# A change to a kernel

A Trainium2 kernel in raw Bass. Each change is traced through the code before it is run; then its result is given, and at the end why.

## The inputs

From the reference program:

~~~python
kernel_name = 'mk_gnn_preln_d4_gnn_r32_c6fd5d'
~~~

The reference program's inputs, by name, type and shape:

~~~text
x: float32 [3125, 64]
src: int32 [103125]
dst: int32 [103125]
edge_attr_64: float32 [103125, 64]
edge_attr_64_n2: float32 [103125, 64]
edge_type_8: int32 [103125]
edge_weight: float32 [103125]
L0_gnn_W_self: float32 [2, 64, 64]
L0_gnn_W_neigh: float32 [2, 64, 64]
L0_gnn_b_neigh: float32 [2, 64]
L1_gnn_a_mu0: float32 [64]
L1_gnn_a_ls0: float32 [64]
L1_gnn_a_mu1: float32 [64]
L1_gnn_a_ls1: float32 [64]
L1_gnn_W0: float32 [64, 64]
L1_gnn_b0: float32 [64]
L1_gnn_W1: float32 [64, 64]
L1_gnn_b1: float32 [64]
L2_gnn_W1l: float32 [64, 320]
L2_gnn_b1l: float32 [320]
L2_gnn_W1r: float32 [64, 320]
L2_gnn_b1r: float32 [320]
L2_gnn_att1: float32 [5, 64]
L2_gnn_bias1: float32 [64]
L2_gnn_W2l: float32 [64, 320]
L2_gnn_b2l: float32 [320]
L2_gnn_W2r: float32 [64, 320]
L2_gnn_b2r: float32 [320]
L2_gnn_att2: float32 [5, 64]
L2_gnn_bias2: float32 [64]
L2_gnn_Wfc: float32 [64, 64]
L2_gnn_bfc: float32 [64]
L3_gnn_W1: float32 [8, 64, 64]
L3_gnn_Q1: float32 [8, 64, 4]
L3_gnn_K1: float32 [8, 64, 4]
L3_gnn_b1: float32 [64]
L3_gnn_W2: float32 [8, 64, 64]
L3_gnn_Q2: float32 [8, 64, 4]
L3_gnn_K2: float32 [8, 64, 4]
L3_gnn_b2: float32 [64]
~~~

## The kernel

This version passes the check below. Parts that the changes do not touch are left out, as marked.

~~~python
import concourse.bass as bass
from concourse import mybir
from concourse.alu_op_type import AluOpType as ALU
from contextlib import ExitStack
F32 = mybir.dt.float32
BF16 = mybir.dt.bfloat16
I32 = mybir.dt.int32
ACT = mybir.ActivationFunctionType
AX = mybir.AxisListType.X
P = 128
N = 3125
E = 103125
D = 64
BN = 125
# ... lines 15 to 18 left out
NS = NT * P
# ... lines 20 to 22 left out
U = K * HALF
TURNS = NCH // U
# ... lines 25 to 30 left out
BANK = 512
R = 8
HA = 5
HR = 4
# ... lines 35 to 37 left out
SLOPE = 0.2
FAR = -1e30
SRC, SRC_TYPE, DLOC, WEIGHT, SRC_LO, SRC_HI, TYPE, SRC_FIFTH = range(8)
assert NCH * C >= E + NB * C and NCH % U == 0 and NS >= NCH
def build(nc, io, out):
    ctx = ExitStack()
    with ctx:
        phase = [0]
        def sb(name, shape, dt=F32, stack=ctx, side=None):
            return stack.enter_context(nc.sbuf_tensor(f"{name}_{phase[0]}", shape, dt, side=side))
        def pb(name, shape, dt=F32, stack=ctx):
            return stack.enter_context(nc.psum_tensor(f"{name}_{phase[0]}", shape, dt))
        def sem(name):
            return ctx.enter_context(nc.semaphore(name))
# ... lines 52 to 56 left out
        xl_table = nc.dram_tensor("xl_table", [N, HA * D + HA], F32, kind="Internal").ap()
# ... lines 58 to 60 left out
        stash_a = nc.dram_tensor("stash_a", [NG, P, HALF * (HA * D + HA)], F32, kind="Internal").ap()
# ... lines 62 to 71 left out
        att_bc = sb("att_bc", [P, 2, HA * D])
        w2 = sb("w2", [D + 1, 4, HA * D])
# ... lines 74 to 92 left out
        def link(ins):
            steps[0] += 1
            ins.then_inc(dve_step, 1)
            nc.vector.wait_ge(dve_step, steps[0])
# ... lines 97 to 117 left out
            def at(self, n):
                return self.base + self.credit + n
# ... lines 120 to 129 left out
        def norm(act, dve, part_of, st_tiles, scale=None):
# ... lines 131 to 139 left out
            link(v.tensor_tensor(cen[:, :, :], X[:, :, :], mean[:, :].unsqueeze(2).to_broadcast([BN, NB, D]), ALU.subtract))
# ... lines 141 to 147 left out
            for g in range(NB // NW):
                some = slice(NW * g, NW * (g + 1))
                v.scalar_tensor_tensor(H[:, some, :], cen[:, some, :], 0.0, var[:, some].unsqueeze(2).to_broadcast([BN, NW, D]),
# ... lines 151 to 158 left out
        with st:
# ... lines 160 to 199 left out
            ps_cnt = pb("ps_cnt", [P, BANK], F32, st)
            ps_row = pb("ps_row", [P, BANK], F32, st)
            ps_turn = pb("ps_turn", [P, 2, 2 * BANK], F32, st)
            with nc.Block() as block:
                @block.sync
                def _(sp):
# ... lines 206 to 217 left out
                    for n in range(2):
                        sp.dma_start(att_bc[:, n, :], io[f"L2_gnn_att{n + 1}"].rearrange("h f -> (h f)").partition_broadcast(P)).then_inc(s_x, 16)
# ... lines 220 to 245 left out
                def _(pool):
# ... lines 247 to 254 left out
                    for t in range(NT):
                        pool.indirect_dma_start(got[:, t, :, :].rearrange("p c a -> p (c a)"), None, meta,
                                                bass.IndirectOffsetOnAxis(e0i[:, t:t + 1], 0)).then_inc(s_got, 16)
# ... lines 258 to 289 left out
                def _(dve):
# ... lines 291 to 315 left out
                    link(v.tensor_tensor(cmp[:, :, :], cid[:, :].unsqueeze(2).to_broadcast([P, NT, NB]),
                                         cs[:, :].unsqueeze(1).to_broadcast([P, NT, NB]), ALU.is_ge))
                    link(v.tensor_reduce(be[:, 0, :], cmp[:, :, :], AX, ALU.add))
                    link(v.tensor_scalar(be[:, 0, :], be[:, 0, :], -1.0, None, ALU.add))
                    link(v.tensor_tensor(prod[:, :, :], cmp[:, :, :], dpad[:, :].unsqueeze(1).to_broadcast([P, NT, NB]), ALU.mult))
                    link(v.tensor_reduce(padc[:, :], prod[:, :, :], AX, ALU.add))
                    link(v.tensor_tensor(prod[:, :, :], cmp[:, :, :], nb[:, :].unsqueeze(1).to_broadcast([P, NT, NB]), ALU.mult))
# ... lines 323 to 328 left out
                    for b in range(PER, NB, PER):
                        link(v.tensor_scalar(later[:, :], be[:, 0, :], float(b), float(BANK - PER * (D + 1)), ALU.is_ge, ALU.mult))
# ... lines 331 to 425 left out
        chunk_done = Counted("chunks_done", U)
# ... lines 427 to 429 left out
        dest_made = Counted("dest_rows_made")
        z_made = Counted("z_made", 16)
# ... lines 432 to 438 left out
        def blocks_of(chunk, n, row=None, most=NB - 1):
            return nc.values_load_multi_w_load_instructions(
                (rows[0:1, 0, :] if row is None else row)[:, bass.ds(chunk, n)], engines=[mybir.EngineType.PE], min_val=0, max_val=most,
# ... lines 442 to 444 left out
        def chunks_free(engine, i, k):
            engine.wait_ge(chunk_done.sem, chunk_done.at((i - 1) * U + HALF * (k + 1)))
# ... lines 447 to 450 left out
        def keep_index(act, IDX, index, i, k):
            nc.scalar.activation(IDX[:, k, :], index[:, bass.ds(i * U + HALF * k, HALF)], ACT.Copy).then_inc(index_kept.sem, 1)
        def gather_loop(pool, G, width, table, IDX, free, count=HALF):
            with pool.Fori(0, TURNS) as i:
                for k in range(K):
# ... lines 456 to 459 left out
                    for q in range(count):
                        pool.indirect_dma_start(G[:, HALF * k + q, 0:width], None, table,
                                                bass.IndirectOffsetOnAxis(IDX[:, k, q:q + 1], 0)
                                                ).then_inc(gathered[k].sem, 16)
        def make_onehots(S, i, k, pos):
            return nc.vector.tensor_tensor(
                S[:, group_of(k), :], pos[:, 0:BN].unsqueeze(1).to_broadcast([P, HALF, BN]),
                dloc[:, bass.ds(i * U + HALF * k, HALF)].unsqueeze(2).to_broadcast([P, HALF, BN]), ALU.is_equal)
        def load_onehots(sp, S, i, k):
            sp.dma_start(S[:, group_of(k), :].rearrange("p c d -> p (c d)"),
                         onehots_dram[bass.ds(K * i + k, 1), :, :].rearrange("o p r -> (o p) r")).then_inc(onehots_in[k].sem, 16)
        def zero_sums(ps, zero, banks):
            for k in range(banks):
                nc.tensor.matmul(ps[:, k * BANK:(k + 1) * BANK], zero[:, 0:P], zero[:, :], start=True, stop=True)
        def sum_chunk(ps_sum, S, j, M, width, at):
            return nc.tensor.matmul(ps_sum[0:BN, bass.ds(at, width)], S[:, j, :], M,
# ... lines 476 to 487 left out
        def dense(cat, k, pieces, take, before=None, after=None, sp_program=None, between=None, act_between=None, also=None, slices=None):
            phase[0] += 1
            es = ExitStack()
            with es:
                catT = sb("catT", [P, 2, P], F32, es)
                ps_t = pb("ps_t", [P, 2, BANK], F32, es)
                ps_o = pb("ps_o", [P, 2, 2, BANK], F32, es)
# ... lines 495 to 558 left out
        def bcn(ap):
            return ap.unsqueeze(1).to_broadcast([BN, NB, D])
        def bcd(ap):
            return ap.unsqueeze(2).to_broadcast([BN, NB, D])
# ... lines 563 to 582 left out
        def load_low_row(sp, LR, i, k, fetch=FETCH):
            sp.wait_ge(low_made.sem, low_made.at(K * (i - 1) + k + 1))
            sp.dma_start(LR[0:BN, k, :], low_rows[bass.ds(K * i + k, 1), HALF - fetch:HALF, :].rearrange("o q c -> (o q c)").partition_broadcast(BN)
# ... lines 586 to 598 left out
        def make_low_onehots(dve, LR, OT, HI, ids, i, k, fetch=FETCH, fifths=None):
# ... lines 600 to 602 left out
            v.tensor_tensor(OT[0:BN, k, :, :, :], LR[0:BN, k, :].rearrange("p (g e) -> p g e", e=P).unsqueeze(2).to_broadcast([BN, fetch, FIVE, P]),
                            ids[0:BN, 0:FIVE].unsqueeze(1).unsqueeze(3).to_broadcast([BN, fetch, FIVE, P]), ALU.is_equal).then_inc(low_made.sem, 1)
            v.tensor_tensor(HI[:, k, :, :], pos[:, 0:FIVE].unsqueeze(1).to_broadcast([P, fetch, FIVE]),
                            (fifth_all if fifths is None else fifths)[:, bass.ds(i * U + HALF * k + HALF - fetch, fetch)].unsqueeze(2).to_broadcast([P, fetch, FIVE]),
                            ALU.is_equal).then_inc(high_made.sem, 1)
        def pick_rows(dve, HI, BR, ps_G, G, i, k, fetch=FETCH, rows_of=None):
# ... lines 609 to 611 left out
            if rows_of is None:
                chunks_free(dve, i, k)
                dest = G[:, HALF * k + HALF - fetch:HALF * (k + 1), :]
# ... lines 615 to 617 left out
            for g in range(fetch):
                dve.wait_ge(row_picked.sem, row_picked.at(fetch * n + g - 1))
                dve.wait_ge(bank_made.sem, bank_made.at(fetch * n + g + 1))
                v.tensor_tensor(BR[:, (fetch * k + g) % 2, :, :], ps_G[:, (fetch * k + g) % 2, 0:D * FIVE].rearrange("p (f b) -> p f b", b=FIVE),
                                HI[:, k, g, :].unsqueeze(1).to_broadcast([P, D, FIVE]), ALU.mult).then_inc(bank_picked.sem, 1)
# ... lines 623 to 632 left out
        def weighted_sums(CAT, inv_deg, has, hist):
            phase[0] += 1
            es = ExitStack()
            with es:
                IDX = sb("index", [P, K, HALF], I32, es)
                W = sb("weights", [P, K, HALF], F32, es)
                G = sb("gathered_rows", [P, U, D], F32, es)
                M = sb("messages", [P, U, D + 1], F32, es)
                S = sb("onehots", [P, U, BN], F32, es)
                if hist:
                    Lo = sb("onehots_low", [P, U, BN], BF16, es)
                    Hi = sb("onehots_high", [P, U, NB], BF16, es)
                else:
                    SN = sb("onehots_narrow", [P, U, BN], BF16, es)
                    ST = sb("onehots_turned", [P, U, P], BF16, es)
                zero = sb("zero_bank", [P, BANK], F32, es)
# ... lines 649 to 655 left out
                ps_G = pb("ps_G", [P, 2, BANK], F32, es)
                ps_sum = pb("ps_sum", [P, 4 * BANK], F32, es)
                ps_hist = pb("ps_hist", [P, BANK], F32, es) if hist else None
                ids = pb("ps_ids", [P, BANK], F32, es)
                ps_pos = ids[:, FIVE:FIVE + P]
                ps_T = pb("ps_T", [P, HALF, P], BF16, es) if not hist else None
                ready, finished, placed = (once(x) for x in ("set_up", "loop_over", "places_loaded"))
                with nc.Block() as block:
# ... lines 664 to 675 left out
                    def _(pool):
                        gather_loop(pool, G, D, node_table, IDX, chunks_free, HALF - FETCH)
                    @block.scalar
                    def _(act):
                        for k in range(K):
                            keep_index(act, IDX, src_all, 0, k)
                        with act.Fori(0, TURNS) as i:
                            for k in range(K):
                                n = K * i + k
                                if hist:
                                    act.wait_ge(onehot_made.sem, onehot_made.at(n + 1))
                                    act.dma_start(onehots_dram[bass.ds(n, 1), :, :].rearrange("o p r -> (o p) r"),
                                                  S[:, group_of(k), :].rearrange("p c d -> p (c d)")).then_inc(stashed[k].sem, 16)
                                else:
# ... lines 690 to 695 left out
                                    act.dma_start(turned_dram[bass.ds(n, 1), :, :].rearrange("o p r -> (o p) r"),
                                                  ST[0:BN, group_of(k), :].rearrange("p c s -> p (c s)")).then_inc(stashed[k].sem, 16)
                                nc.scalar.activation(W[:, k, :], weight_all[:, bass.ds(i * U + HALF * k, HALF)], ACT.Copy).then_inc(weights_kept.sem, 1)
# ... lines 699 to 701 left out
                                for q in range(HALF):
                                    last = nc.scalar.activation(M[:, HALF * k + q, 0:D], G[:, HALF * k + q, :], ACT.Copy,
# ... lines 704 to 707 left out
                    def _(dve):
# ... lines 709 to 716 left out
                        pick_rows(dve, HI, BR, ps_G, G, 0, 0)
                        def turn(i, last_turn):
                            for k in range(K):
                                if hist:
                                    chunks_free(dve, i, k)
                                    dve.wait_ge(stashed[k].sem, stashed[k].at(16 * i))
                                    for tile, field, w in ((Lo, low_all, BN), (Hi, high_all, NB)):
                                        v.tensor_tensor(tile[:, group_of(k), :],
                                                        ps_pos[:, 0:w].unsqueeze(1).to_broadcast([P, HALF, w]),
                                                        field[:, bass.ds(i * U + HALF * k, HALF)].unsqueeze(2).to_broadcast([P, HALF, w]), ALU.is_equal)
# ... lines 727 to 729 left out
                                if not (last_turn and k == K - 1):
                                    pick_rows(dve, HI, BR, ps_G, G, i, k + 1)
# ... lines 732 to 736 left out
                        banks = [(slice(b, min(b + PER, NB)), ps_sum[0:BN, b // PER * BANK:b // PER * BANK + (min(b + PER, NB) - b) * (D + 1)]
# ... lines 738 to 747 left out
                        for some, ps in banks:
                            last = v.tensor_tensor(CAT[:, some, D:2 * D], ps[:, :, 0:D],
                                                   inv_deg[:, some].unsqueeze(2).to_broadcast([BN, ps.shape[1], D]), ALU.mult)
                        link(last)
                    @block.tensor
                    def _(pe):
# ... lines 754 to 762 left out
                        def turn(i, last_turn):
                            for k in range(K):
                                n = K * i + k
                                if k % 2 == 0:
                                    at = blocks_of(i * U + HALF * k, PAIR, places[0:1, :], (NB - 1) * (D + 1) + (NB - 1) // PER * (BANK - PER * (D + 1)))
# ... lines 768 to 792 left out
                        else:
                            nc.tensor.matmul(ps_sum[:, 3 * BANK + 3 * P:4 * BANK], zero[:, 0:P], zero[:, 0:P], start=False, stop=True,
# ... lines 795 to 804 left out
        def attribute_sums(AGG, attr, mu, spread, norm_in):
            phase[0] += 1
            es = ExitStack()
            with es:
                IDX = sb("index", [P, K, HALF], I32, es)
                G = sb("gathered_rows", [P, U, D], F32, es)
                A = sb("attributes", [P, U, D], F32, es)
                M = sb("messages", [P, U, D], F32, es)
                S = sb("onehots", [P, U, BN], F32, es)
                zero = sb("zero_bank", [P, BANK], F32, es)
# ... lines 815 to 820 left out
                ps_G = pb("ps_G", [P, 2, BANK], F32, es)
                ps_sum = pb("ps_sum", [P, 4 * BANK], F32, es)
                ps_A = pb("ps_A", [P, HALF, D], F32, es)
                ps_c = pb("ps_c", [P, BANK], F32, es)
                ids = ps_c[:, 2 * D:2 * D + FIVE]
                ready, finished = (once(x) for x in ("set_up", "loop_over"))
                with nc.Block() as block:
                    def load_attributes(queue, engine, i, k, q):
                        first = nc.values_load_multi_w_load_instructions(
                            rows[0:1, 1, bass.ds(i * U + HALF * k + q, 4)], engines=[engine],
                            min_val=0, max_val=E - 1, skip_runtime_bounds_check_because="clipped to E - 1")[1]
                        for r in range(4):
                            queue.dma_start(A[:, HALF * k + q + r, :], attr[bass.ds(first[r], C), :]).then_inc(attr_loaded[k].sem, 16)
# ... lines 834 to 850 left out
                    def _(pool):
                        gather_loop(pool, G, D, node_table, IDX, chunks_free, HALF - FETCH)
                    @block.vector
                    def _(dve):
# ... lines 855 to 862 left out
                        pick_rows(dve, HI, BR, ps_G, G, 0, 0)
                        def turn(i, last_turn):
                            for k in range(K):
                                n = K * i + k
                                dve.wait_ge(attr_loaded[k].sem, attr_loaded[k].at(16 * HALF * (i + 1)))
                                v.tensor_tensor(A[:, group_of(k), :], A[:, group_of(k), :], ps_c[:, 0:D].unsqueeze(1).to_broadcast([P, HALF, D]),
# ... lines 869 to 871 left out
                                v.tensor_tensor(ps_A[:, :, :], A[:, group_of(k), :], ps_c[:, D:2 * D].unsqueeze(1).to_broadcast([P, HALF, D]),
# ... lines 873 to 876 left out
                                v.tensor_tensor(M[:, group_of(k), :], G[:, group_of(k), :], ps_A[:, :, :], ALU.mult).then_inc(msg_made.sem, 1)
                                if not (last_turn and k >= K - 2):
                                    make_low_onehots(dve, LR, OT, HI, ids, i, k + 2)
                                if not (last_turn and k == K - 1):
                                    pick_rows(dve, HI, BR, ps_G, G, i, k + 1)
# ... lines 882 to 887 left out
                    def _(pe):
# ... lines 889 to 894 left out
                        def turn(i, last_turn):
                            for k in range(K):
                                n = K * i + k
                                if k % 2 == 0:
                                    at = blocks_of(i * U + HALF * k, PAIR)
# ... lines 900 to 909 left out
                        nc.tensor.matmul(ps_sum[:, 3 * BANK + 3 * P:4 * BANK], zero[:, 0:P], zero[:, 0:P], start=False, stop=True,
# ... lines 911 to 941 left out
        with ls:
# ... lines 943 to 947 left out
            for l in range(2):
# ... lines 949 to 952 left out
                def between(dve, b):
                    ready_rows(dve, b, lambda some: nc.vector.scalar_tensor_tensor(
                        H[:, some, :], H[:, some, :], 0.0, norm_of[:, 0, some].unsqueeze(2).to_broadcast([BN, NW, D]), ALU.max, ALU.mult))
# ... lines 956 to 977 left out
        row_masks_dram = nc.dram_tensor("row_masks", [HA, 6 * NS], F32, kind="Internal").ap()
        PEN_L, PEN_R, CONT, LAST = range(4)
        ROW_L, ROW_R, ROW_C, LINK_L, LINK_R, LINK_C = range(6)
        def segments_phase():
            phase[0] += 1
            es = ExitStack()
            with es:
                masks = sb("masks", [P, 4, NT, C], F32, until_stored, "right")
                row_m = sb("row_masks", [HA, 6, NS], F32, until_stored, "right")
                ends = sb("ends", [P, 2, NT, HA], F32, es)
                ends_r = sb("ends_r", [HA, 2, NS], F32, es)
                single = sb("single", [HA, NS], F32, es)
                link_n = sb("link_n", [HA, NS], F32, es)
                ps_r = pb("ps_r", [P, 2, 2 * BANK], F32, es)
                ps_c = pb("ps_c", [P, BANK], F32, es)
                ps_w = pb("ps_w", [P, BANK], F32, es)
                ends_made, ends_turned, links_made, links_turned, masks_made, masks_stored, products = (once(x) for x in (
                    "ends_made", "ends_turned", "links_made", "links_turned", "masks_made", "masks_stored", "weight_products"))
                with nc.Block() as block:
                    @block.vector
                    def _(dve):
                        v = nc.vector
                        link(v.tensor_copy(ends[:, 0, :, :], key[:, :, 0].unsqueeze(2).to_broadcast([P, NT, HA])))
                        v.tensor_copy(ends[:, 1, :, :], key[:, :, C - 1].unsqueeze(2).to_broadcast([P, NT, HA])).then_inc(ends_made, 1)
# ... lines 1002 to 1008 left out
                        link(v.tensor_copy(ends_r[:, :, :], ps_r[0:HA, :, 0:NS]))
# ... lines 1010 to 1022 left out
                        link(v.tensor_scalar(masks[:, LAST, :, C - 1], ps_c[:, 0:NT * HA].rearrange("p (t h) -> p t h", h=HA)[:, :, 0],
# ... lines 1024 to 1028 left out
                    def _(pe):
                        pe.wait_ge(ends_made, 1)
                        for k in range(2):
                            for t in range(NT):
                                last = nc.tensor.transpose(ps_r[0:HA, k, t * P:(t + 1) * P], ends[:, k, t, :], ident[:, :])
# ... lines 1034 to 1041 left out
                        for t in range(NT):
                            last = nc.tensor.transpose(ps_c[:, t * HA:(t + 1) * HA], link_n[:, t * P:(t + 1) * P], ident[0:HA, 0:HA])
# ... lines 1044 to 1070 left out
        def softmax_phase(SCORE, heads, leaky, with_self, masks, last_at=None):
            phase[0] += 1
            es = ExitStack()
            with es:
                row_m = sb("row_masks", [HA, 6, NS], F32, es)
# ... lines 1076 to 1082 left out
                ps_t = pb("ps_t", [P, 2, 2 * BANK], F32, es)
                ps_r = pb("ps_r", [P, 2 * BANK], F32, es)
                ps_c = pb("ps_c", [P, BANK], F32, es)
# ... lines 1086 to 1092 left out
                with nc.Block() as block:
# ... lines 1094 to 1098 left out
                    def _(pe):
                        for n in range(len(fields)):
                            if n >= 2:
                                pe.wait_ge(sm_copied_in.sem, sm_copied_in.at(n - 1))
                            for t in range(NT):
                                last = nc.tensor.transpose(ps_t[:, n % 2, t * P:(t + 1) * P], SCORE[:, t * P:(t + 1) * P, n], ident[:, :])
# ... lines 1105 to 1128 left out
                    def _(act):
# ... lines 1130 to 1146 left out
                        for n, (place, _, _) in enumerate(leaving):
                            act.wait_ge(sm_turned_out.sem, sm_turned_out.at(n + 1))
                            nc.scalar.activation(last_at[:, :] if place is None else SCORE[:, :, place], ps_t[:, n % 2, 0:NS], ACT.Copy
                                                 ).then_inc(sm_copied_out.sem, 1)
                    @block.vector
                    def _(dve):
# ... lines 1153 to 1193 left out
                        for h in range(heads):
                            dve.wait_ge(sm_copied_in.sem, sm_copied_in.at(h + 1))
                            if leaky:
                                link(v.scalar_tensor_tensor(A[:, h, :], A[:, h, :], SLOPE, A[:, h, :], ALU.mult, ALU.max))
# ... lines 1198 to 1227 left out
                if with_self:
                    sm_own_exp.over(1)
                    for c in (sm_all_made, sm_log_made, sm_seed_made, sm_own_made):
                        c.over(heads)
                sm_out_made.over(heads)
                for c in (sm_turned_in, sm_copied_in):
                    c.over(len(fields))
                for c in (sm_turned_out, sm_copied_out):
                    c.over(len(leaving))
                sm_exp_asked.over(2 if with_self else heads)
                if with_self:
                    sm_exp_made.over(1)
                for c in (sm_ends_made, sm_ends_turned, sm_carry_made, sm_carry_turned):
                    c.over(len(rounds))
        mult_made = Counted("products_made")
        act_multiplied = Counted("products_of_scalar")
        last_added = Counted("last_heads_added")
        folded = Counted("heads_folded")
        own_copied = Counted("own_shares_copied")
        shares_kept = Counted("shares_kept")
        reduced = Counted("scores_reduced")
        rows_turned = Counted("fetched_rows_turned", 1)
        rows_kept = Counted("turned_rows_kept", 1)
        typed_made = Counted("rows_by_type_made", 1)
        typed_picked = Counted("rows_by_type_picked", 1)
        row_typed = Counted("rows_of_type_made", 1)
        scored = Counted("scores_kept", 4)
        def load_turned(sp, ST, i, k):
            sp.dma_start(ST[0:BN, group_of(k), :].rearrange("p c s -> p (c s)"),
                         turned_dram[bass.ds(K * i + k, 1), :, :].rearrange("o p r -> (o p) r")).then_inc(loaded[k].sem, 16)
        def stash_group(queue, G, width, stash, i, k):
            queue.wait_ge(gathered[k].sem, gathered[k].at(16 * HALF * (i + 1)))
            queue.sem_inc(sp_seen if width > 2 * D else act_seen, 1)
            queue.dma_start(stash[bass.ds(K * i + k, 1), :, :].rearrange("o p r -> (o p) r"),
                            G[:, group_of(k), 0:width].rearrange("p c f -> p (c f)")).then_inc(stashed[k].sem, 16)
        def pair_scores(SCORE, XR, l, masks):
            phase[0] += 1
            FA = HA * D
            GW = FA + HA
            PW = FA + 2 * HA
            QD = 4
            QT = U // QD
            PT = U // 2
            ZB = 4
            es = ExitStack()
            with es:
                IDX = sb("index", [P, K, HALF], I32, es)
                G = sb("gathered_rows", [P, U, GW], F32, es)
                ST = sb("onehots_turned", [P, U, P], BF16, es)
                WIDE = U // 2
# ... lines 1278 to 1285 stand in the diff
                        def turn(i, last_turn):
                            for k in range(K):
                                stash_group(sp, G, GW, stash_a, i, k)
                                if last_turn and k >= K // 2:
                                    continue
                                ahead, slot = i + (k + K // 2) // K, (k + K // 2) % K
                                sp.wait_ge(z_made.sem, z_made.at(4 * (K * i + k - 1)))
                                sp.sem_inc(sp_seen, 1)
                                load_turned(sp, ST, ahead, slot)
                        for k in range(K // 2):
                            load_turned(sp, ST, 0, k)
                        load_masks(sp, masks)
                        with sp.Fori(0, TURNS - 1) as i:
                            turn(i, False)
                        turn(TURNS - 1, True)
                        for k in range(K):
                            sp.wait_ge(stashed[k].sem, stashed[k].at(16 * TURNS))
                    @block.gpsimd
                    def _(pool):
                        def added_and_stashed(pool, i, k):
                            pool.wait_ge(z_made.sem, z_made.at(4 * (K * (i - 1) + k + 1)))
                            pool.sem_inc(pool_seen, 1)
                            pool.wait_ge(stashed[k].sem, stashed[k].at(16 * i))
                        gather_loop(pool, G, GW, xl_table, IDX, added_and_stashed)
                    @block.tensor
                    def _(pe):
                        for c in (z_made, self_kept, scored, *stashed):
                            nc.tensor.nop().then_inc(c.sem, c.credit)
                        with pe.Fori(0, TURNS) as i:
                            for m in range(PT):
                                n = PT * i + m
# ... lines 1317 to 1327 stand in the diff
                    def _(act):
                        for k in range(K):
                            keep_index(act, IDX, src_all, 0, k)
                        def widen(i, m):
                            i, m = i + m // PT, m % PT
                            j = 2 * m
                            if m % 4 == 0:
                                act.wait_ge(loaded[m // 4].sem, loaded[m // 4].at(16 * i + 16))
                            nc.scalar.activation(SW[0:BN, j % WIDE:j % WIDE + 2, :], ST[0:BN, j:j + 2, :], ACT.Copy).then_inc(widened.sem, 1)
# ... lines 1337 to 1343 stand in the diff
                                if m % 4 == 3:
                                    act.wait_ge(gathered[m // 4].sem, gathered[m // 4].at(16 * HALF * (i + 1)))
                                    keep_index(act, IDX, src_all, i + 1, m // 4)
                        for m in range(4):
                            widen(0, m)
                        with act.Fori(0, TURNS - 1) as i:
                            turn(i, False)
                        turn(TURNS - 1, True)
                    @block.vector
                    def _(dve):
                        v = nc.vector
                        def add(i, p):
                            i, p = i + p // QT, p % QT
                            n = QT * i + p
                            if p % 2 == 0:
                                dve.wait_ge(gathered[p // 2].sem, gathered[p // 2].at(16 * HALF * (i + 1)))
# ... lines 1360 to 1372 stand in the diff
                        def score(i, p):
                            dve.wait_ge(reduced.sem, reduced.at(QT * i + p + 1))
                            v.tensor_tensor(SCORE[:, bass.ds(i * U + QD * p, QD), 0:HA], RED[:, p % 2, :, :], Z[:, p % ZB, :, FA:GW], ALU.add).then_inc(scored.sem, 1)
                        def turn(i, last_turn):
                            for p in range(QT):
                                if not (last_turn and p >= QT - 2):
                                    add(i, p + 2)
                                reduce(i, p)
# ... lines 1381 to 1387 stand in the diff
                        weigh(0, 0)
                        with dve.Fori(0, TURNS - 1) as i:
                            turn(i, False)
                        turn(TURNS - 1, True)
                for c in (*loaded, *stashed):
                    c.over(16 * TURNS)
                for c in gathered:
                    c.over(16 * HALF * TURNS)
                for c in (dest_made, z_made, self_kept, widened):
                    c.over(NCH // 2)
                index_kept.over(GROUPS + K)
                for c in (mult_made, reduced, scored):
                    c.over(NCH // QD)
        def relation_scores(SCORE, XQ, src_type, types, fifths, l, masks):
            phase[0] += 1
            FR = D + HR
            ONE = 1
            LAST_J = HALF - ONE
            es = ExitStack()
            with es:
                IDX = sb("index", [P, K, HALF], I32, es)
                G = sb("gathered_rows", [P, U, FR], F32, es)
                ST = sb("onehots_turned", [P, U, P], BF16, es)
                T1 = sb("onehots_type", [P, K, HALF, 3 * R], F32, es)
                PQ = sb("picked", [P, K, HALF, 3 * R, HR], F32, es)
                thrice = sb("types_thrice", [P, 3 * R], F32, es)
                RED = sb("query_scores", [P, K, HALF, HR], F32, es)
                LR = sb("low_rows", [P, K, P], F32, es)
                OT = sb("low_onehots", [P, K, ONE, FIVE, P], BF16, es)
                HI = sb("fifth_onehots", [P, K, ONE, FIVE], F32, es)
                HP = sb("table_parts", [BN, 3, FIVE, D, FIVE], BF16, es)
                rest = sb("table_rest", [BN, FIVE, D, FIVE], F32, es)
                BR = sb("rows_by_feature", [P, 2, D, FIVE], F32, es)
                XF = sb("fetched_rows", [P, 2, D], F32, es)
                XT = sb("fetched_turned", [D, 2, P], F32, es)
                WB = sb("rows_by_type", [P, FR, R], F32, es)
                QH = HALF // 2
                QW = 3 * R * HR
                ps_Q = pb("ps_Q", [P, 2, BANK], F32, es)
                ps_G = pb("ps_G", [P, 2, BANK], F32, es)
                ps_W = pb("ps_W", [P, 2 * BANK], F32, es)
                ps_X = pb("ps_X", [P, BANK], F32, es)
                ids = pb("ps_ids", [P, BANK], F32, es)
                by_type = w3[0:D, l, :, :].rearrange("i r f -> i f r")
                keys_by_type = wkq[0:D, l, 0, :, :].rearrange("i r h -> i h r")
                with nc.Block() as block:
                    @block.sync
                    def _(sp):
                        def turn(i, last_turn):
                            for k in range(K):
# ... lines 1438 to 1450 left out
                    def _(pool):
                        gather_loop(pool, G, FR, rel_table, IDX, rows_free, LAST_J)
                    @block.tensor
                    def _(pe):
# ... lines 1455 to 1469 left out
                        def turn(i, last_turn):
                            for k in range(K):
                                n = K * i + k
                                if k % 2 == 0:
                                    at = blocks_of(i * U + HALF * k, PAIR)
                                pe.wait_ge(loaded[k].sem, loaded[k].at(16 * i + 16))
                                pe.wait_ge(mult_made.sem, mult_made.at(n))
                                for q in range(HALF):
                                    j = HALF * k + q
                                    last = nc.tensor.matmul(ps_Q[:, q // QH, q % QH * QW:(q % QH + 1) * QW], ST[0:BN, j, :],
                                                            XQ[:, bass.ds(at[j % PAIR] * QW, QW)], start=True, stop=True)
                                last.then_inc(dest_made.sem, 1)
# ... lines 1482 to 1500 left out
                    def _(act):
# ... lines 1502 to 1507 left out
                        def turn(i, last_turn):
                            for k in range(K):
# ... lines 1510 to 1514 left out
                                act.dma_start(stash_r[bass.ds(K * i + k, 1), :, :].rearrange("o p r -> (o p) r"),
                                              G[:, group_of(k), :].rearrange("p c f -> p (c f)")).then_inc(stashed[k].sem, 16)
# ... lines 1517 to 1527 left out
                    def _(dve):
                        v = nc.vector
                        def types_at(i, k):
                            i, k = i + k // K, k % K
                            v.tensor_tensor(T1[:, k, :, :], thrice[:, :].unsqueeze(1).to_broadcast([P, HALF, 3 * R]),
                                            types[:, bass.ds(i * U + HALF * k, HALF)].unsqueeze(2).to_broadcast([P, HALF, 3 * R]), ALU.is_equal).then_inc(leaky_made.sem, 1)
                        def pick_type(i, k):
# ... lines 1535 to 1539 left out
                            v.tensor_tensor(WB[:, :, :], ps_W[:, 0:FR * R].rearrange("p (f r) -> p f r", r=R),
                                            T1[:, k, LAST_J, 0:R].unsqueeze(1).to_broadcast([P, FR, R]), ALU.mult).then_inc(typed_picked.sem, 1)
# ... lines 1542 to 1544 left out
                            v.tensor_reduce(G[:, HALF * k + LAST_J, :], WB[:, :, :], AX, ALU.add).then_inc(row_typed.sem, 1)
# ... lines 1546 to 1549 left out
                        def turn(i, last_turn):
                            for k in range(K):
                                n = K * i + k
                                dve.wait_ge(leaky_made.sem, leaky_made.at(n + 1))
                                dve.wait_ge(dest_made.sem, dest_made.at(n + 1))
                                v.tensor_tensor(PQ[:, k, :, :, :].rearrange("p (b c) x h -> p b (c x) h", b=2),
                                                ps_Q[:, :, 0:QH * QW].rearrange("p b (x h) -> p b x h", h=HR),
                                                T1[:, k, :, :].rearrange("p (b c) x -> p b (c x)", b=2).unsqueeze(3).to_broadcast([P, 2, QH * 3 * R, HR]),
                                                ALU.mult).then_inc(mult_made.sem, 1)
                                dve.wait_ge(mult_made.sem, mult_made.at(n + 1))
# ... lines 1560 to 1570 left out
                                v.tensor_tensor(SCORE[:, bass.ds(i * U + HALF * k, HALF), :], RED[:, k, :, :],
                                                G[:, group_of(k), D:FR], ALU.add).then_inc(chunk_done.sem, HALF)
                        for c in (rows_turned, row_typed):
                            dve.sem_inc(c.sem, c.credit)
                        link(v.memset(SCORE[:, NCH:NS, :], 0.0))
                        link(v.tensor_copy(thrice[:, :].rearrange("p (s r) -> p s r", r=R), pos[:, 0:R].unsqueeze(1).to_broadcast([P, 3, R])))
# ... lines 1577 to 1593 left out
                for c in (dest_made, leaky_made, mult_made, reduced, rows_turned, rows_kept, typed_made, typed_picked, row_typed):
                    c.over(GROUPS)
                picks_over(ONE)
        def shared_sums(SUM, SCORE, heads, width, stash, with_self, last_load=None, last_at=None):
            phase[0] += 1
            out_w = D + heads
            HT = 4
# ... lines 1601 to 1603 left out
            with es:
                G = sb("kept_rows", [P, HT * HALF, width], F32, es)
# ... lines 1606 to 1611 left out
                zero = sb("zero_bank", [P, BANK], F32, es)
                ps_sum = pb("ps_sum", [P, 7 * BANK], F32, es)
                ready, finished = (once(x) for x in ("set_up", "loop_over"))
                with nc.Block() as block:
                    @block.sync
                    def _(sp):
                        def load_rows(i, h):
                            sp.dma_start(G[:, HALF * h:HALF * (h + 1), :].rearrange("p c f -> p (c f)"),
                                         stash[bass.ds(HT * i + h, 1), :, :].rearrange("o p r -> (o p) r")).then_inc(arrived[h].sem, 16)
                        def turn(i):
                            for h in range(HT):
                                if with_self:
                                    sp.wait_ge(mult_made.sem, mult_made.at(HT * i + h + 1))
# ... lines 1625 to 1643 left out
                    def _(dve):
                        v = nc.vector
                        v.memset(zero[:, :], 0.0).then_inc(ready, 1)
                        with dve.Fori(0, LT) as i:
                            for h in range(HT):
                                n = HT * i + h + 1
                                half = slice(HALF * h, HALF * (h + 1))
                                share = SCORE[:, bass.ds(HALF * (HT * i + h), HALF), :]
# ... lines 1652 to 1655 left out
                                if with_self:
                                    dve.wait_ge(msg_made.sem, msg_made.at(n - 2))
                                    v.tensor_tensor(PR[:, h % 2, :, 0:DH, :], G[:, half, 0:DH * D].rearrange("p c (h f) -> p c h f", f=D),
                                                    share[:, :, 0:DH].unsqueeze(3).to_broadcast([P, HALF, DH, D]), ALU.mult).then_inc(mult_made.sem, 1)
                                    v.tensor_tensor(M[:, half, D:out_w], share[:, :, heads:2 * heads],
                                                    last_at[:, bass.ds(HALF * (HT * i + h), HALF)].unsqueeze(2).to_broadcast([P, HALF, heads]),
                                                    ALU.mult).then_inc(own_copied.sem, 1)
                                    dve.wait_ge(act_multiplied.sem, act_multiplied.at(AO * n))
                                    dve.wait_ge(mult_made.sem, mult_made.at(n))
                                    v.tensor_tensor(PR[:, h % 2, :, 3, :], PR[:, h % 2, :, 3, :], PR[:, h % 2, :, 4, :], ALU.add).then_inc(last_added.sem, 1)
                                    dve.wait_ge(mult_made.sem, mult_made.at(n))
# ... lines 1667 to 1670 left out
                                else:
                                    v.tensor_scalar(M[:, half, D:out_w], share, 1.0, None, ALU.mult).then_inc(own_copied.sem, 1)
                                    v.tensor_tensor(M[:, half, 0:D].rearrange("p c (h f) -> p c h f", h=heads),
                                                    G[:, half, 0:D].rearrange("p c (h f) -> p c h f", h=heads),
                                                    share.unsqueeze(3).to_broadcast([P, HALF, heads, D // heads]), ALU.mult).then_inc(msg_made.sem, 1)
                        dve.wait_ge(finished, 1)
                        link(v.tensor_copy(SUM[:, :, :], sums(ps_sum, out_w)))
                    if with_self:
                        @block.scalar
                        def _(act):
                            with act.Fori(0, LT) as i:
                                for h in range(HT):
                                    act.wait_ge(msg_made.sem, msg_made.at(HT * i + h - 1))
                                    nc.scalar.activation(SH[:, h % 2, :, :], SCORE[:, bass.ds(HALF * (HT * i + h), HALF), DH:heads], ACT.Copy).then_inc(shares_kept.sem, 1)
                                    act.wait_ge(shares_kept.sem, shares_kept.at(HT * i + h + 1))
                                    act.wait_ge(arrived[h].sem, arrived[h].at(16 * i + 16))
                                    for q in range(HALF):
                                        for k in range(DH, heads):
                                            nc.scalar.activation(PR[:, h % 2, q, k, :], G[:, HALF * h + q, k * D:(k + 1) * D], ACT.Copy,
                                                                 scale=SH[:, h % 2, q, k - DH:k - DH + 1]).then_inc(act_multiplied.sem, 1)
                    @block.tensor
                    def _(pe):
# ... lines 1693 to 1710 left out
                        nc.tensor.matmul(ps_sum[:, 6 * BANK + 3 * P:7 * BANK], zero[:, 0:P], zero[:, 0:P], start=False, stop=True,
# ... lines 1712 to 1716 left out
                if with_self:
                    for c in (mult_made, last_added, folded, shares_kept):
# ... lines 1719 to 1729 left out
        for l in range(2):
            FA = HA * D
            GW = FA + HA
            PW = FA + 2 * HA
            ls = ExitStack()
            with ls:
                phase[0] += 1
                SCORE = sb("score", [P, NS, 2 * HA], F32, ls)
                LAST_AT = sb("last_at", [P, NS], F32, ls)
                xs = ExitStack()
                with xs:
                    XR = sb("xr", [BN, NB * PW], F32, xs)
                    XRv = XR[:, :].rearrange("p (b f) -> p b f", f=PW)
                    BG = 5
                    xt = ExitStack()
                    with xt:
                        XLg = sb("xl", [BN, 2, BG, GW], F32, xt)
                        TMP = sb("own_z", [BN, BG, GW], F32, xt)
                        own_red = sb("own_red", [BN, BG, HA], F32, xt)
                        att_l = sb("att_above", [BN, FA], F32, xt)
                        WA = sb("weights_att", [P, 2, GW], F32, xt)
                        xl_stored = once("xl_stored")
                        def before(dve):
                            v = nc.vector
                            link(v.tensor_scalar(att_l[:, :], att_bc[0:BN, l, :], 1.0 - SLOPE, None, ALU.mult))
                            link(v.memset(WA[:, :, :], 0.0))
                            for k in range(2):
                                link(v.tensor_copy(WA[0:D + 1, k, 0:FA], w2[:, 2 * l + k, :]))
                                link(v.tensor_tensor(TMP[0:D + 1, 0, 0:FA], WA[0:D + 1, k, 0:FA], att_bc[0:D + 1, l, :], ALU.mult))
                                link(v.tensor_reduce(WA[0:D + 1, k, FA:GW], TMP[0:D + 1, 0, 0:FA].rearrange("p (h f) -> p h f", f=D), AX, ALU.add))
                                link(v.tensor_scalar(WA[0:D + 1, k, FA:GW], WA[0:D + 1, k, FA:GW], SLOPE, None, ALU.mult))
                        def take(dve, b, ps):
# ... lines 1762 to 1764 left out
                            return nc.vector.tensor_copy(XLg[:, g % 2, b % BG, :], ps[:, 0, 0:GW])
                        def take_xr(act, b, ps_o):
                            for of in (b - 1, b) if b == NB - 1 else (b - 1,) if b > 0 else ():
                                act.wait_ge(multiplied_b.sem, multiplied_b.at(of + 1))
                                nc.scalar.activation(XRv[:, of, 0:GW], ps_o[0:BN, of % 2, 1, 0:GW], ACT.Copy).then_inc(xr_taken.sem, 1)
                        def between(dve, b):
# ... lines 1771 to 1777 left out
                            link(v.tensor_tensor(TMP[:, :, :], xl, xr[:, :, 0:GW], ALU.add))
                            link(v.scalar_tensor_tensor(TMP[:, :, 0:FA], TMP[:, :, 0:FA], 0.0, att_l[:, :].unsqueeze(1).to_broadcast([BN, BG, FA]), ALU.max, ALU.mult))
                            link(v.tensor_reduce(own_red[:, :, :], TMP[:, :, 0:FA].rearrange("p b (h f) -> p b h f", f=D), AX, ALU.add))
                            link(v.tensor_tensor(xr[:, :, GW:PW], own_red[:, :, :], TMP[:, :, FA:GW], ALU.add))
                        def store(sp, l=l):
                            if l == 0:
                                sp.wait_ge(masks_stored, 32)
                            for g in range(NB // BG):
# ... lines 1786 to 1788 left out
                                sp.dma_start(xl_table.rearrange("(p b) f -> p (b f)", p=BN)[:, g * BG * GW:(g + 1) * BG * GW],
# ... lines 1790 to 1800 left out
                    pair_scores(SCORE, XR, l, masks)
                softmax_phase(SCORE, HA, False, True, masks, LAST_AT)
                kept.close()
                hold = ExitStack()
                SUM = sb("sums", [BN, NB, D + HA], F32, hold, "right")
                XL = sb("xl_again", [BN, NB, GW], F32, hold, "right")
# ... lines 1807 to 1810 left out
                shared_sums(SUM, SCORE, HA, GW, stash_a, True, load_xl, LAST_AT)
                phase[0] += 1
                def own_rows(dve, g, SUM=SUM, XL=XL, lone=lone, xl_back=xl_back, l=l):
                    v = nc.vector
                    if g == 0:
                        link(v.tensor_scalar(lone[:, :], deg_in[:, :], 0.0, None, ALU.is_equal))
                        link(v.tensor_tensor(SUM[:, :, D:], SUM[:, :, D:], lone[:, :].unsqueeze(2).to_broadcast([BN, NB, HA]), ALU.add))
                        dve.wait_ge(xl_back, 16)
                    some = slice(NW * g, NW * (g + 1))
                    heads = XL[:, some, 0:FA].rearrange("p b (h f) -> p b h f", f=D)
                    link(v.tensor_tensor(heads, heads, SUM[:, some, D:].unsqueeze(3).to_broadcast([BN, NW, HA, D]), ALU.mult))
# ... lines 1822 to 1825 left out
                    link(v.scalar_tensor_tensor(heads[:, :, 0, :], heads[:, :, 0, :], 1.0 / HA,
                                                bc_n[:, 4 + l, :].unsqueeze(1).to_broadcast([BN, NW, D]), ALU.mult, ALU.add))
# ... lines 1828 to 1843 left out
        for l in range(2):
            FR = D + HR
            ls = ExitStack()
            with ls:
                phase[0] += 1
                SCORE = sb("score", [P, NS, HR], F32, ls)
                xs = ExitStack()
                with xs:
# ... lines 1852 to 1884 left out
                    relation_scores(SCORE, XQ, kept_types[:, 0, :], kept_types[:, 1, :].bitcast(F32), kept_types[:, 2, :].bitcast(F32), l, masks)
                softmax_phase(SCORE, HR, True, False, masks)
                kept.close()
                SUM = sb("sums", [BN, NB, D + HR], F32, ls)
                shared_sums(SUM, SCORE, HR, FR, stash_r, False)
                with nc.Block() as block:
                    @block.vector
                    def _(dve):
# ... lines 1893 to 1895 left out
                        link(v.tensor_tensor(H[:, :, :].rearrange("p b (h f) -> p b h f", h=HR), SUM[:, :, 0:D].rearrange("p b (h f) -> p b h f", h=HR),
                                             SUM[:, :, D:].unsqueeze(3).to_broadcast([BN, NB, HR, DR]), ALU.mult))
# ... lines 1898 to 1938 left out
~~~

## The check

Each version is built for the chip and then run in the instruction-level simulator with its race detector on. The run must end, and the outputs must be finite and agree with the reference within bounds. A version can fail by a data race, a semaphore race, a deadlock, NaN or inf, wrong values, a read of memory that it has not written, or a refusal by the build. The simulator fills memory that was never written with NaN and refuses most reads of bytes that still belong to an earlier tile. The race detector takes semaphore waits and drains, with what follows from them, as order. Queue order serves between TensorE's matmuls and transposes, except in the row-tile case below; on another engine it does not order a compute instruction's write after an earlier compute instruction's read, whatever the distance. It also counts as data races, when nothing orders them, two engines on one PSUM bank and 32-partition quadrant, reads included; two matmuls from different row tiles of one tiling mode into one bank and quadrant; and two Pool instructions in which different Q7 cores both read or both write the same 16 partitions, the cores being counted from each operand's start partition. A wait on an engine's compute instruction covers its earlier compute instructions. Most reads of SBUF or PSUM bytes last written under another tensor's name are refused, padding included.

## Change 1, to the kernel above

~~~diff
--- before.py
+++ after.py
@@ -1278,8 +1278,9 @@
                 SW = sb("onehots_wide", [P, WIDE, P], F32, es)
                 Z = sb("z", [P, ZB, QD, GW], F32, es)
                 RED = sb("scores_quad", [P, 2, QD, HA], F32, es)
-                ps_Z = pb("ps_Z", [P, 2, 2, BANK], F32, es)
-                ps_att = pb("ps_att", [P, BANK], F32, es)
+                ZP = 4
+                att_w = sb("attention_above", [P, FA], F32, es)
+                ps_Z = pb("ps_Z", [P, ZP, 2, BANK], F32, es)
                 with nc.Block() as block:
                     @block.sync
                     def _(sp):
@@ -1317,11 +1318,11 @@
                                 if m % 8 == 0:
                                     at = blocks_of(i * U + 2 * m, PAIR)
                                 pe.wait_ge(widened.sem, widened.at(n + 1))
-                                pe.wait_ge(z_made.sem, z_made.at(n - 1))
-                                pe.wait_ge(self_kept.sem, self_kept.at(n - 1))
+                                pe.wait_ge(z_made.sem, z_made.at(n + 1 - ZP))
+                                pe.wait_ge(self_kept.sem, self_kept.at(n + 1 - ZP))
                                 for q in range(2):
                                     j = 2 * m + q
-                                    last = nc.tensor.matmul(ps_Z[:, m % 2, q, 0:PW], SW[0:BN, j % WIDE, :],
+                                    last = nc.tensor.matmul(ps_Z[:, m % ZP, q, 0:PW], SW[0:BN, j % WIDE, :],
                                                             XR[:, bass.ds(at[j % PAIR] * PW, PW)], start=True, stop=True)
                                 last.then_inc(dest_made.sem, 1)
                     @block.scalar
@@ -1337,7 +1338,7 @@
                         def turn(i, last_turn):
                             for m in range(PT):
                                 act.wait_ge(dest_made.sem, dest_made.at(PT * i + m + 1))
-                                nc.scalar.activation(SCORE[:, bass.ds(i * U + 2 * m, 2), HA:2 * HA], ps_Z[:, m % 2, :, GW:PW],
+                                nc.scalar.activation(SCORE[:, bass.ds(i * U + 2 * m, 2), HA:2 * HA], ps_Z[:, m % ZP, :, GW:PW],
                                                      ACT.Copy).then_inc(self_kept.sem, 1)
                                 if not (last_turn and m >= PT - 4):
                                     widen(i, m + 4)
@@ -1360,13 +1361,13 @@
                             dve.wait_ge(scored.sem, scored.at(n + 1 - ZB))
                             for e in range(2):
                                 j = QD * p + 2 * e
-                                dve.wait_ge(self_kept.sem, self_kept.at(2 * n + e + 1))
-                                v.tensor_tensor(Z[:, p % ZB, 2 * e:2 * e + 2, :], G[:, j:j + 2, :], ps_Z[:, e, :, 0:GW], ALU.add).then_inc(z_made.sem, 1)
+                                dve.wait_ge(dest_made.sem, dest_made.at(2 * n + e + 1))
+                                v.tensor_tensor(Z[:, p % ZB, 2 * e:2 * e + 2, :], G[:, j:j + 2, :], ps_Z[:, (2 * p + e) % ZP, :, 0:GW], ALU.add).then_inc(z_made.sem, 1)
                         def weigh(i, p):
                             i, p = i + p // QT, p % QT
                             z = Z[:, p % ZB, :, 0:FA]
                             dve.wait_ge(z_made.sem, z_made.at(2 * (QT * i + p + 1)))
-                            v.scalar_tensor_tensor(z, z, 0.0, ps_att[:, 0:FA].unsqueeze(1).to_broadcast([P, QD, FA]), ALU.max, ALU.mult).then_inc(mult_made.sem, 1)
+                            v.scalar_tensor_tensor(z, z, 0.0, att_w[:, 0:FA].unsqueeze(1).to_broadcast([P, QD, FA]), ALU.max, ALU.mult).then_inc(mult_made.sem, 1)
                         def reduce(i, p):
                             dve.wait_ge(mult_made.sem, mult_made.at(QT * i + p + 1))
                             v.tensor_reduce(RED[:, p % 2, :, :], Z[:, p % ZB, :, 0:FA].rearrange("p c (h f) -> p c h f", f=D), AX, ALU.add).then_inc(reduced.sem, 1)
@@ -1381,7 +1382,7 @@
                                 if not (last_turn and p == QT - 1):
                                     weigh(i, p + 1)
                                 score(i, p)
-                        link(v.tensor_scalar(ps_att[:, 0:FA], att_bc[:, l, :], 1.0 - SLOPE, None, ALU.mult))
+                        link(v.tensor_scalar(att_w[:, 0:FA], att_bc[:, l, :], 1.0 - SLOPE, None, ALU.mult))
                         link(v.memset(SCORE[:, NCH:NS, :], 0.0))
                         add(0, 0)
                         add(0, 1)
~~~

### Trace

1. The diff, hunk by hunk, all inside `pair_scores`.
- Hunk 1: `ps_Z` grows from `[P, 2, 2, BANK]` to `[P, ZP, 2, BANK]` with `ZP = 4`; the PSUM tensor `ps_att` goes; an SBUF tensor `att_w` `[P, FA]` comes.
- Hunk 2: the TensorE waits on `z_made` and `self_kept` move from `at(n - 1)` to `at(n + 1 - ZP)`; the matmul writes slot `m % ZP`.
- Hunk 3: the ScalarE copy into `SCORE[..., HA:2 * HA]` reads `ps_Z[:, m % ZP, :, GW:PW]`.
- Hunk 4: in `add`, the wait on `self_kept.at(2 * n + e + 1)` becomes a wait on `dest_made.at(2 * n + e + 1)`, and the read moves to slot `(2 * p + e) % ZP`; `weigh` reads `att_w`.
- Hunk 5: the set-up `tensor_scalar` writes `att_w`.

2. Space. `ps_Z` is now 4 × 2 × 512 fp32 = 16 KiB per partition, which is 8 banks of 2 KiB, the whole of PSUM. Before it was 4 banks plus 1 for `ps_att`. Is another PSUM tensor live? `pair_scores` allocates no other, the tensors of `dense` belong to its own `es` stack, and `softmax_phase`, which runs next, allocates 4 + 2 + 1 = 7 banks, so at most one bank could be held from outside. No printed line holds one; the tensors on `ctx` stand partly in left-out lines. In SBUF, `att_w` adds FA = 320 × 4 = 1280 bytes per partition, a small growth whose total cannot be formed.

3. Sizes. FA = 320, GW = 325, PW = 330, so each matmul output `0:PW` fits a 512-column bank. The definitions of K and HALF are left out, but the printed code fixes them: `loaded[m // 4]` covers four pairs, so HALF = 8; `z_made.at(4 * (K * i + k - 1))` agrees, with four pair increments per group. PT = U / 2 = 4K is therefore a multiple of 4, and QT = 2K.

4. Slot agreement. TensorE and ScalarE use `m % 4` for pair n = PT·i + m; since 4 divides PT this equals n % 4 across turns. VectorE in `add` handles pair 2p + e of the turn after `p % QT`, slot `(2p + e) % 4`. Pairs 0, 1, 2, 3 give slots 0, 1, 2, 3; pair 4 gives slot 0; the last pair of a turn, PT − 1, gives slot 3, and pair 0 of the next turn slot 0. All three engines name the same slot. Slot s is banks 2s and 2s + 1.

5. TensorE reuse of a slot. Pair n overwrites the slot of pair n − 4. It waits for `z_made.at(n - 3)` and `self_kept.at(n - 3)`. `at` adds base and credit, and the credit is posted by `nc.tensor.nop().then_inc(c.sem, c.credit)`, so `at(x)` means x real increments. For n = 4 that is one increment on each: the VectorE add and the ScalarE copy of pair 0 have both completed. For n = 0 the argument is −3; `z_made` has credit 16, and the credit of `self_kept` is defined in left-out lines. `scored` is waited at `n + 1 - ZB` = −3 with credit 4. For the last pair, NCH/2 − 1, the waits ask for NCH/2 − 4 increments, and both counters reach NCH/2. The write after both reads is ordered.

6. `att_w`. The writer is `link(v.tensor_scalar(att_w[:, 0:FA], att_bc[:, l, :], ...))`, over all 128 partitions and 320 columns, and `link` makes VectorE wait for it before `add(0, 0)`. The reader `weigh` now has two SBUF tensor inputs, `z` and `att_w`, both starting at partition 0, so the start partitions match as the compiler back end requires. Against the GpSimd queue this costs port contention only. The values equal those `ps_att` held.

7. The changed wait in `add`. Is the read ordered after the matmul? `last.then_inc(dest_made.sem, 1)` sits on the second matmul of pair n, and the Trainium skill page "TensorE: Matmul & The Clock Gate" states that matmuls finish in program order. `dest_made.at(2n + e + 1)` therefore covers both banks of pair 2n + e. The read-after-write holds.

8. What did the old wait also give? Before, the chain per pair was matmul → `dest_made` → ScalarE copy of `ps_Z[:, slot, :, GW:PW]` → `self_kept` → VectorE add of `ps_Z[:, slot, :, 0:GW]`. Now both readers hang on the same count. Pair 0: ScalarE runs `act.wait_ge(dest_made.sem, dest_made.at(1))` and reads columns 325 to 329 of banks 0 and 1 on partitions 0 to 127. VectorE in `add(0, 0)` with e = 0 waits for `gathered[0]`, `scored.at(-3)` and `dest_made.at(1)`, then reads columns 0 to 324 of banks 0 and 1 on partitions 0 to 127. Same banks, all four quadrants, two engines.

9. Does another path order the two reads?
- ScalarE copy before VectorE add: `gathered[0].at(16 * HALF)` follows the Pool gathers of turn 0, whose indices come from `keep_index(act, IDX, src_all, 0, k)`, issued before any copy. `scored.at(-3)` is met by the credit. `dest_made.at(1)` follows `widened.at(1)`, from `widen(0, 0)`, which precedes the copy on the ScalarE queue. None passes through the copy of pair 0. VectorE no longer waits on `self_kept` anywhere in the printed block.
- VectorE add before ScalarE copy: ScalarE waits only on `dest_made`, `loaded` and `gathered`. `dest_made.at(1)` follows `z_made.at(-3)`, which involves no add.

A middle pair n: the matmul waits on `widened.at(n + 1)`, made by `widen(i, m + 4)` just after the copy of pair n − 4, and on `self_kept.at(n - 3)`, which is the same copy. The copy of pair n itself follows `dest_made.at(n + 1)` and so cannot lie behind it. The last pair repeats the pattern. The two reads stay unordered on every pair.

10. Do disjoint columns and read-only access save it? The check counts two engines on one bank and quadrant as a race, reads included. The Trainium skill page "PSUM — Partial Sum Buffer" reports the collision for a ScalarE read with a VectorE read, also on disjoint columns of one bank.

11. Remaining places. `SW` reuse: `widen(i, m + 4)` comes after ScalarE's wait on `dest_made.at(n + 1)`, unchanged. `SCORE` columns `0:HA` from VectorE and `HA:2 * HA` from ScalarE are disjoint SBUF bytes, and the memset covers rows `NCH:NS`, outside the copies. Cycles: the TensorE waits are looser, and the `add` wait is on an earlier event than before, so no new cycle forms. The `over` counts of `dest_made`, `z_made` and `self_kept` still match NCH/2 increments; each counter has one incrementing instruction stream apart from the credit.

12. Weighing. The build is expected to go through, since 8 banks fit and the new operands are legal; the residual doubt is a PSUM or SBUF tensor in left-out lines. In the run, the first pair of the first `pair_scores` call has ScalarE and VectorE reading banks 0 and 1 with no wait between them in either direction, and that lack of order holds on every schedule. The forecast is a data race in the form of a PSUM bank conflict on `ps_Z`.

Verdict before the run: it fails with a data race (chance of passing: 4 in 100).

### Result

The version failed with a data race.

~~~text
PsumBankConflict: PSUM bank conflict (core 0): DVE READ(ps_Z_14) and the earlier Activation READ(ps_Z_14) both use PSUM bank 0, partitions 0-31, and nothing orders them: the earlier instruction is Activation instruction #3719 and engine DVE is only synchronized with Activation instructions through #3715.
Prior Instruction I-10075 : ACT Activation out=[dt.float32@score_12_set:R[Activation_tmp_10073][[8960, 128], [10, 2], [1, 5]]] in=[dt.float32@ps_Z_14_set+325:[[4096, 128], [512, 2], [1, 5]], 0, 1, 0] func=ActivationFunctionType.Copy  update:S[self_scores_kept]++1
Current Instruction I-10414 : DVE TensorTensor wait:S[dest_rows_made]>=1 out=[dt.float32@z_14_set:[[5200, 128], [1, 650]]] in=[dt.float32@gathered_rows_14_set:[[10400, 128], [1, 650]], dt.float32@ps_Z_14_set:[[4096, 128], [512, 2], [1, 325]]] op=AluOpType.add  update:S[z_made]++1
~~~

## Trying a fix

Step 9 found this fault: Activation I-10075 and DVE I-10414 read bank 0 of `ps_Z_14`; DVE waits only for `dest_rows_made` >= 1. A repair must order the two reads of each pair; waiting on `self_kept` does so and still covers the matmul.

~~~diff
--- before.py
+++ after.py
@@ -1362,5 +1362,5 @@
                             for e in range(2):
                                 j = QD * p + 2 * e
-                                dve.wait_ge(dest_made.sem, dest_made.at(2 * n + e + 1))
+                                dve.wait_ge(self_kept.sem, self_kept.at(2 * n + e + 1))
                                 v.tensor_tensor(Z[:, p % ZB, 2 * e:2 * e + 2, :], G[:, j:j + 2, :], ps_Z[:, (2 * p + e) % ZP, :, 0:GW], ALU.add).then_inc(z_made.sem, 1)
                         def weigh(i, p):
~~~

Each VectorE add now follows the ScalarE copy of its pair, which itself follows the matmul, and TensorE rewrites a slot only after both reads. The four slots and `att_w` stay. The copies never wait for the add of the same pair, so no cycle arises. The build already accepted the eight banks and the SBUF total. The remaining doubt is a second fault behind the first, such as the early waits against the unseen credit of `self_kept`, which looks unlikely. Chance of passing: 95 in 100.

The patched version passed the check.

The run confirms that the restored wait closes the race; the patched version was not run on a chip. It cures the fault and gives up only the earlier start of the add that the change's new wait allowed. That run tests the four slots and `att_w` together, with the same wait in `add` as before the change. In the try's cause, "DVE waits only for `dest_rows_made` >= 1" is too narrow: `add` also waits on `gathered` and `scored`, neither of which follows that copy.

## Why change 1 failed

The check states the deciding rule: two engines on one PSUM bank and 32-partition quadrant must be ordered, reads included. Before the change, the VectorE wait on `self_kept` put the ScalarE copy of each pair ahead of its add.

By the Trainium skill page "PSUM — Partial Sum Buffer", a chip raises `PSUM_COLLISION` when the two reads meet in one bank and quadrant at the same time, and colliding reads mostly return wrong data.

The trace in hindsight. The forecast was right. Steps 8, 9 and 10 hold and decide it. The message confirms U = 32 (10400 / 325), so PT = 16, a multiple of 4 as step 3 derived, and a `ps_Z` row of 4096 fp32, the 8 banks of step 2. Step 3 says that the printed code fixes both K and HALF; it fixes HALF only, and nothing rests on K, since PT is 4K. Steps 2 and 5 left doubts that rested on left-out lines. The run settles the space doubt, since the build went through, and the patched version, with the same TensorE waits, settles the `self_kept` credit of step 5 in the simulator.

To carry over. When a wait is moved from a middle engine's semaphore to the producer's, list every other engine that reads or writes the same PSUM bank and quadrant, and check whether the old wait was the only order between those accesses. Disjoint columns and read-only access do not remove the need for it.
